# A change to a kernel

A Trainium2 kernel in raw Bass. Each change is traced through the code before it is run; then its result is given, and at the end why.

## The inputs

From the reference program:

~~~python
kernel_name = 'mk_decoder_preln_d1_seqx_r8_495d3c'
~~~

The reference program's inputs, by name, type and shape:

~~~text
x: float32 [4, 256, 256]
ctx_512: float32 [4, 256, 64]
L0_attn_Wqkv: float32 [768, 256]
L0_attn_Wout: float32 [256, 256]
L0_xattn_Wq: float32 [64, 64]
L0_xattn_Wk: float32 [64, 64]
L0_xattn_gamma_raw: float32 []
L0_ffn_gate_w: float32 [256, 64]
L0_ffn_bias: float32 [64]
L0_ffn_w_gate: float32 [64, 256, 96]
L0_ffn_w_up: float32 [64, 256, 96]
L0_ffn_w_down: float32 [64, 96, 256]
L0_ffn_ws_gate: float32 [256, 96]
L0_ffn_ws_up: float32 [256, 96]
L0_ffn_ws_down: float32 [96, 256]
~~~

## The kernel

This version passes the check below. Parts that the changes do not touch are left out, as marked.

~~~python
from contextlib import ExitStack
import numpy as np
import concourse.bass as bass
from concourse import mybir
F32 = mybir.dt.float32
BF16 = mybir.dt.bfloat16
I32 = mybir.dt.int32
ALU = mybir.AluOpType
ACT = mybir.ActivationFunctionType
AX = mybir.AxisListType.X
P = 128
B, S, E = 4, 256, 256
T = B * S
NT = T // P
TPB = S // P
H, D = 16, 16
DC = 64
HC = 4
TOPA = max(1, int(S * 0.3))
NE, KE, FF = 64, 6, 96
# ... lines 21 to 25 left out
EPG = 8
PPG = EPG // 2
NSM = NE // EPG
# ... lines 29 to 60 stand in the diff
    return AREAS[area].index(name)
def decoder_kernel(nc, x, cosT, sinT, ctxT, wxT, wqkvT, woT, gamma, gate_w, bias, w_gu, w_dn, ws_gu, ws_dn, out):
    qk_dram = nc.dram_tensor("qk_parts", [B, 3, 2 * E, S], BF16, kind="Internal").ap()
    x3_dram = nc.dram_tensor("moe_input", [T, E], F32, kind="Internal").ap()
    z_dram = nc.dram_tensor("expert_rows", [T * 8, E], F32, kind="Internal").ap()
    with ExitStack() as ctx:
# ... lines 67 to 72 left out
        res = sb("res", [P, NT, E])
        x3 = sb("x3", [P, NT, E])
        x3T = sb("x3T", [P, 2, T])
        adj = sb("adj", [P, NT, S])
        ring = sb("ring", [P, RP, 2, 2, 2, FF])
# ... lines 78 to 99 left out
        def cut(phase, *shape, dt=F32):
            n = int(np.prod(shape))
            words = n if dt != BF16 else (n + 1) // 2
            a = arena[:, at[phase]:at[phase] + words]
            at[phase] += words
            pass
            if dt != F32:
                a = a.bitcast(dt)
            names = "abcde"[:len(shape)]
            if len(shape) > 1:
                a = a.rearrange(f"p ({' '.join(names)}) -> p {' '.join(names)}",
                                **{k: v for k, v in zip(names[1:], shape[1:])})
            return a
        AT = "attention"
        wqkv = cut(AT, 2, 3 * E)
        wo = cut(AT, 2, E)
        cosb = cut(AT, S)
        sinb = cut(AT, S)
        masks = cut(AT, P, dt=BF16)
        sel = cut(AT, H, P, dt=BF16)
        xn = cut(AT, 2, TPB, E)
        xnT = cut(AT, 2, 2, S)
# ... lines 122 to 129 stand in the diff
        nmp = cut(AT, TPB, P, dt=BF16)
        nmT = cut(AT, S, dt=BF16)
        prob = cut(AT, 6, 1024)
        oT = cut(AT, 4, S)
        otok = cut(AT, TPB, E)
        onT = cut(AT, 2, S)
        rec = cut(AT, TPB, H)
        mix = otok
        simS = cut(AT, NT, S)
        work = cut(AT, 2, S)
        best = cut(AT, 2, 8)
        ctxs = prob[:, 0, :]
        wx = prob[:, 1, 0:2 * P].rearrange("p (a b) -> p a b", a=2)
# ... lines 143 to 184 left out
        unit = pb("unit", [P, 2, 1024])
        proj = pb("proj", [P, 1024])
        gen = pb("gen", [P, 512])
        outp = pb("outp", [P, 512])
        genb = gen[:, :].bitcast(BF16)
        x_in = [sem(f"x_in{b}") for b in range(B)]
        ctx_in, gamma_in, rope_in, wqkv_in, wo_in, moe_in = (sem(n) for n in ("ctx_in", "gamma_in", "rope_in", "wqkv_in", "wo_in", "moe_in"))
        parts_out = [sem(f"parts_out{b}") for b in range(B)]
        stack_in = [sem(f"stack_in{b}") for b in range(B)]
        x3_out = sem("x3_out")
        z_zeroed = sem("z_zeroed")
        ring_in = [sem(f"ring_in{i}") for i in range(RP)]
# ... lines 197 to 201 left out
        full = {a: sem(f"{a}_full") for a in AREAS}
        free = {"gen": sem("gen_free"), "proj": sem("proj_free"), "out": sem("out_free"),
                "unit": [sem("unit_free0"), sem("unit_free1")]}
        ident_ready, pads_ready, const_ready, order_ready, pick_ready, vals_init = (
            sem(n) for n in ("ident_ready", "pads_ready", "const_ready", "order_ready", "pick_ready", "vals_init"))
        zero_ready = sem("zero_ready")
        gamma_sig = sem("gamma_sig")
        var_ready, rstd_ready = sem("var_ready"), sem("rstd_ready")
        xn_ready, shuffled, sin_done, roped, part0, rest_ready, part1, part2 = (
            sem(n) for n in ("xn_ready", "shuffled", "sin_done", "roped", "part0", "rest_ready", "part1", "part2"))
        shift_ready, prob_ready, sim_ready, adj_half, adj_row = (
            sem(n) for n in ("shift_ready", "prob_ready", "sim_ready", "adj_half", "adj_row"))
        x3_ready = sem("x3_ready")
# ... lines 215 to 222 left out
        def filled(eng, area, name):
            eng.wait_ge(full[area], nth(area, name) + 1)
        def emptied(eng, area, name):
            n = nth(area, name)
            if area == "unit":
                eng.wait_ge(free["unit"][n % 2], n // 2 + 1)
            else:
                eng.wait_ge(free[area], n + 1)
# ... lines 231 to 238 left out
        def _(sp):
            xv = x.rearrange("(t p) e -> p t e", p=P)
            sp.dma_start(ctxs[0:DC, :], ctxT).then_inc(ctx_in, 16)
            sp.dma_start(wx[0:DC, :, 0:DC], wxT.rearrange("a k n -> k a n")).then_inc(ctx_in, 16)
            sp.dma_start(res[:, 0:TPB, :], xv[:, 0:TPB, :]).then_inc(x_in[0], 16)
            sp.dma_start(wqkv, wqkvT.rearrange("(c p) n -> p c n", p=P)).then_inc(wqkv_in, 16)
            sp.dma_start(cosb, cosT).then_inc(rope_in, 16)
            sp.dma_start(sinb, sinT).then_inc(rope_in, 16)
            sp.dma_start(gam[:, 0:1], gamma.to_broadcast((P, 1))).then_inc(gamma_in, 16)
            for b in range(1, B):
                sp.dma_start(res[:, TPB * b:TPB * b + TPB, :], xv[:, TPB * b:TPB * b + TPB, :]).then_inc(x_in[b], 16)
            sp.dma_start(wo, woT.rearrange("(c p) n -> p c n", p=P)).then_inc(wo_in, 16)
            sp.dma_start(gatew[:, :, :], gate_w.rearrange("(c p) n -> p c n", p=P)).then_inc(moe_in, 16)
            sp.dma_start(wsgu[:, :, :], ws_gu.rearrange("(c p) n -> p c n", p=P)).then_inc(moe_in, 16)
            sp.dma_start(wsdn[:, :], ws_dn).then_inc(moe_in, 16)
            sp.dma_start(biasb[:, :], bias.to_broadcast((P, NE))).then_inc(moe_in, 16)
# ... lines 255 to 283 stand in the diff
                sp.wait_ge(y_full, p - RP + 1)
                ring_fill(p)
            for s in range(NX):
                sp.wait_ge(scattered[s], 16 * (NP // NX))
            zv = z_dram.rearrange("(t p k) n -> t p k n", p=P, k=8)
            ov = out.rearrange("(t p) e -> t p e", p=P)
            def rows_in(t):
                sp.dma_start(zin[:, t % NZ], zv[t, :, 0:KE, :]).then_inc(z_in[t % NZ], 16)
            for t in range(NZ):
                rows_in(t)
            for t in range(NT):
                sp.wait_ge(fin_ready, t + 1)
                sp.dma_start(ov[t], fin[:, t % NZ]).then_inc(out_done[t % NZ], 16)
                if t + NZ < NT:
                    rows_in(t + NZ)
            for s in range(NZ):
                sp.wait_ge(out_done[s], 16 * (NT // NZ))
        @block.tensor
        def _(pe):
            mm = nc.tensor.matmul
            def claim(area, name):
                n = nth(area, name)
                if area == "unit":
                    if n >= 2:
                        pe.wait_ge(free["unit"][n % 2], n // 2)
                elif n >= 1:
                    pe.wait_ge(free[area], n)
            def context_projection(m):
                claim("proj", ("QT", 0) if m == 0 else ("KT", 0))
                if m == 0:
                    pe.wait_ge(pads_ready, 1)
                    pe.wait_ge(ctx_in, 32)
                for n in range(2):
                    last = mm(proj[:, n * 512:(n + 1) * 512], wx[:, m, :], ctxs[:, n * 512:(n + 1) * 512], start=True, stop=True)
                last.then_inc(full["proj"], 1)
            def similarity():
                emptied(pe, "proj", ("KT", 0))
                for u in range(2):
                    for j in range(4):
                        t = 4 * u + j
# ... lines 324 to 330 stand in the diff
                for c in range(2):
# ... lines 332 to 337 stand in the diff
                for m in range(4):
# ... lines 339 to 344 stand in the diff
                last.then_inc(full["gen"], 1)
            def s_unit(b, key):
                _, t, u = key
                claim("unit", (key, b))
                n = P * (t + 1)
# ... lines 350 to 356 stand in the diff
                _, kt, u = key
                claim("unit", (key, b))
                w = S - kt * P
# ... lines 360 to 366 stand in the diff
                key0, key1 = ("T", 0, hg), ("T", 1, hg // 2)
                order = T_UNITS
                pe.wait_ge(prob_ready, 6 * b + max(order.index(key0), order.index(key1)) + 1)
                if hg % 2 == 0:
                    claim("out", (hg // 2, b))
                c0 = (hg % 2) * S
                for j in range(4):
                    mm(outp[32 * j:32 * j + 32, c0:c0 + S], vaug[:, b % 3, 0, 4 * hg + j, :],
                       probs_at(key0)[:, j * S:(j + 1) * S], start=True, stop=False, tile_position=(0, 32 * j))
                for j in range(4):
                    k = (4 * hg + j) % 8
                    last = mm(outp[32 * j:32 * j + 32, c0 + P:c0 + S], vaug[:, b % 3, 1, 4 * hg + j, :],
# ... lines 379 to 437 stand in the diff
                    for c in range(2):
                        g = TPB * b + t
                        last = mm(gen[:, t * NE:(t + 1) * NE], x3T[:, c, g * P:(g + 1) * P], gatew[:, c, :], start=(c == 0), stop=(c == 1))
                last.then_inc(full["gen"], 1)
            def shared_in():
                for n in range(2):
                    claim("unit", ("sg", n))
                    for g in range(2):
                        for c in range(2):
                            last = mm(unit_at(("sg", n))[0:FF, g * 512:(g + 1) * 512], wsgu[:, c, g * FF:(g + 1) * FF], x3T[:, c, n * 512:(n + 1) * 512], start=(c == 0), stop=(c == 1))
# ... lines 448 to 485 left out
            def gate_up(p):
                pe.wait_ge(xt_free, p + 1)
                pe.wait_ge(ring_in[p % RP], 32 * (p // RP + 1))
                if p >= 2:
                    pe.wait_ge(hid_ready, p - 1)
                for c in range(2):
                    for e in range(2):
                        last = mm(unit[CP * e:CP * e + CP, 1, (p % 2) * 512:(p % 2) * 512 + 2 * FF], xgT[:, p % 2, c, CP * e:CP * (e + 1)],
                                  ring[:, p % RP, e, c].rearrange("p g f -> p (g f)"), start=(c == 0), stop=(c == 1), tile_position=(0, CP * e))
# ... lines 495 to 500 left out
            def down(p):
                pe.wait_ge(ht_free, p + 1)
                if p >= 2:
                    pe.wait_ge(y_free, p - 1)
                for e in range(2):
                    last = mm(proj[CP * e:CP * e + CP, (p % 2) * 512:(p % 2) * 512 + E], hidT[:, p % 2, CP * e:CP * (e + 1)],
# ... lines 507 to 514 stand in the diff
            positions()
            shared_out()
            slot_map(0)
            slot_map(1)
            emptied(pe, "unit", ("sd", 0))
            emptied(pe, "unit", ("sd", 1))
# ... lines 521 to 532 left out
        def _(sc):
            steps = [0]
            act_fn = nc.scalar.activation
            def link(ins):
                steps[0] += 1
                ins.then_inc(act_step, 1)
                sc.wait_ge(act_step, steps[0])
            def copy_ctx(name, dst):
                filled(sc, "proj", (name, 0))
                nc.scalar.copy(dst, proj[:, :]).then_inc(free["proj"], 1)
            def similarity():
                sc.wait_ge(gamma_in, 16)
                act_fn(gam[:, 1:2], gam[:, 0:1], ACT.Sigmoid).then_inc(gamma_sig, 1)
                for u in range(2):
                    filled(sc, "unit", ("sim", u))
# ... lines 548 to 567 stand in the diff
                filled(sc, "out", (half, b))
# ... lines 569 to 598 stand in the diff
            act_fn(score, logit[:, :, :], ACT.Sigmoid).then_inc(score_ready, 1)
            for n in range(2):
                filled(sc, "unit", ("sg", n))
                act_fn(ssh[0:FF, n * 512:(n + 1) * 512], unit_at(("sg", n))[0:FF, 0:512], ACT.Silu).then_inc(sh_act, 1)
            for p in range(NP + 3):
                if 0 <= p - 1 < NP:
                    q = p - 1
                    sc.wait_ge(gu_full, q + 1)
                    if q >= 2:
                        sc.wait_ge(hid_ready, q - 1)
                    act_fn(act[:, q % 2, :], unit[:, 1, (q % 2) * 512:(q % 2) * 512 + FF], ACT.Silu).then_inc(act_ready, 1)
                if 0 <= p - 3 < NP:
                    q = p - 3
                    sc.wait_ge(y_full, q + 1)
                    if q >= NX:
                        sc.wait_ge(scattered[q % NX], 16 * (q // NX))
                    act_fn(yrow[:, q % NX, :], proj[:, (q % 2) * 512:(q % 2) * 512 + E], ACT.Copy, scale=wslot[:, q:q + 1]).then_inc(y_free, 1)
        @block.gpsimd
        def _(gp):
            steps = [0]
            def link(ins):
                steps[0] += 1
                ins.then_inc(pool_step, 1)
                gp.wait_ge(pool_step, steps[0])
            pool = nc.gpsimd
            link(pool.memset(cexp[:, 0:1], -0.5))
            link(pool.memset(identf[:, :], 0.0))
            pool.affine_select(out=identf[:, :], in_=identf[:, :], compare_op=ALU.not_equal, fill=1.0,
                               base=0, pattern=[[-1, P]], channel_multiplier=1).then_inc(ident_ready, 1)
# ... lines 628 to 633 stand in the diff
                if kind == "ln2":
                    link(end)
                    end = pool.tensor_scalar(rstd[:, k, :], rstd[:, k, :], gam[:, 2:3], None, ALU.mult)
                end.then_inc(rstd_ready, 1)
            def constants():
                link(pool.tensor_copy(identb[:, :], identf[:, :]))
                link(pool.memset(masks, 0.0))
                link(pool.affine_select(out=masks, in_=masks, compare_op=ALU.is_ge, fill=NEG, base=0,
# ... lines 642 to 644 left out
                for j in range(3):
                    end = pool.affine_select(out=sel, in_=sel, compare_op=ALU.not_equal, fill=1.0, base=-16 * j,
                                             pattern=[[-1, H], [0, P]], channel_multiplier=1)
# ... lines 648 to 653 stand in the diff
                for u in range(2):
                    emptied(gp, "unit", ("sim", u))
                    half = adj[:, 4 * u:4 * u + 4, :].rearrange("p t s -> p (t s)")
                    pool.tensor_scalar(half, half, gam[:, 3:4], None, ALU.mult).then_inc(adj_half, 1)
                pool.memset(zero[:, :], 0.0).then_inc(zero_ready, 1)
            def moe_constants():
                link(pool.memset(tri[:, :], 1.0))
                link(pool.affine_select(out=tri[:, :], in_=tri[:, :], compare_op=ALU.is_ge, fill=0.0, base=-1,
                                        pattern=[[1, P]], channel_multiplier=-1))
                link(pool.memset(ones[:, :], 1.0))
                link(pool.iota(iotac[:, :, :], pattern=[[1, CAP], [0, NT]], base=0, channel_multiplier=0, allow_small_or_imprecise_dtypes=True))
                link(pool.memset(keep[:, :, :], 1.0))
# ... lines 666 to 696 stand in the diff
            emptied(gp, "gen", ("onT", B - 1))
            filled(gp, "gen", ("att", B - 1))
            link(pool.memset(gsum, NEG))
            pool.memset(selb[:, 0:NT - 1, :], 0.0).then_inc(pick_ready, 1)
            gp.wait_ge(pick_ready, 1)
# ... lines 702 to 706 left out
            gp.wait_ge(vals_init, 1)
            link(pool.memset(hidT, 0.0))
            pool.memset(hotbuf[:, :, :, CAP:CP, :].rearrange("p a e c t -> p (a e) (c t)"), 0.0).then_inc(vals_init, 1)
            def gather(p):
                gp.wait_ge(index_ready, p // PPG + 1)
                if p >= NX:
                    gp.wait_ge(xt_full, p - NX + 1)
                pool.indirect_dma_start(out=xg[:, p % NX, :], out_offset=None, in_=x3_dram,
                                        in_offset=bass.IndirectOffsetOnAxis(ap=toki[:, p:p + 1], axis=0)).then_inc(gathered[p % NX], 16)
            def scatter(p):
                gp.wait_ge(y_free, p + 1)
# ... lines 718 to 720 left out
            gp.wait_ge(x3_out, 16 * B)
            gp.wait_ge(z_zeroed, 16 * NT)
# ... lines 723 to 729 left out
        def _(ve):
# ... lines 731 to 738 left out
            def link(ins):
                need(mark(ins))
# ... lines 741 to 770 left out
            at_tile = [0]
            def fill(n):
                for _ in range(n):
                    at_tile[0] = max(at_tile[0], next(filler))
            def stats(kind, b, src):
                k = int(kind[2]) - 1
                if NORMS.index((kind, b)):
                    ve.wait_ge(var_ready, NORMS.index((kind, b)))
                ends = [mark(v.bn_stats(st6[:, t, :], src[:, t, :])) for t in range(TPB)]
                for t in range(TPB):
                    need(ends[t])
                    ins = v.bn_aggr(mv[:, k, t, :], st6[:, t, :])
                ins.then_inc(var_ready, 1)
            def normalise(dst, src, kind, b):
                k = int(kind[2]) - 1
                ve.wait_ge(rstd_ready, NORMS.index((kind, b)) + 1)
                for t in range(TPB):
                    ins = v.tensor_scalar(dst[:, t, :], src[:, t, :], mv[:, k, t, 0:1], rstd[:, k, t:t + 1], ALU.subtract, ALU.mult)
                return ins
# ... lines 790 to 810 stand in the diff
                    ve.wait_ge(part2, b)
# ... lines 812 to 841 stand in the diff
                    filled(ve, "gen", ("mT", b - 1))
                link(v.tensor_copy(nmp[:, :, 0:H], nmax))
# ... lines 844 to 857 stand in the diff
                if b >= 1:
# ... lines 859 to 880 stand in the diff
                link(v.tensor_tensor(tb, ls[:, :, 0:n], ls[:, :, n:2 * n], ALU.max))
                link(v.tensor_tensor(lo, ta, tb, ALU.max))
            def route():
                ve.wait_ge(pick_ready, 1)
                ve.wait_ge(score_ready, 1)
                link(v.tensor_tensor(sbias, score, biasb[:, :].unsqueeze(1).broadcast_to((P, NT, NE)), ALU.add))
# ... lines 887 to 929 left out
                v.tensor_scalar(vals[:, :, :, 2], rank, -1.0, None, ALU.add).then_inc(vals_ready, 1)
# ... lines 931 to 934 left out
                v.tensor_tensor(slot, gen[:, :].rearrange("p (t e) -> p e t", t=NT), selm.rearrange("p t e -> p e t"), ALU.add).then_inc(free["gen"], 1)
                ve.wait_ge(free["gen"], n + 1)
# ... lines 937 to 945 left out
            def shared_add():
                for n in range(2):
                    filled(ve, "unit", ("sd", n))
                    r = res[:, 4 * n:4 * n + 4, :].rearrange("p t e -> p (t e)")
                    v.tensor_tensor(r, r, unit_at(("sd", n)), ALU.add).then_inc(unit_free(("sd", n)), 1)
# ... lines 951 to 955 left out
            def indices(g):
# ... lines 957 to 963 left out
                link(v.tensor_tensor(tokf[:, o], info[:, o, :, 0], info[:, o, :, 1], ALU.add))
                v.tensor_copy(toki[:, cols], tokf[:, o])
                link(v.tensor_scalar(tmpf[:, o], info[:, o, :, 6], -16.0 * T, 16.0 * T, ALU.mult, ALU.add))
                link(v.scalar_tensor_tensor(rowf[:, o], tokf[:, o], 8.0, info[:, o, :, 2], ALU.mult, ALU.add))
                link(v.tensor_tensor(rowf[:, o], rowf[:, o], tmpf[:, o], ALU.add))
                link(v.tensor_copy(rowi[:, cols], rowf[:, o]))
# ... lines 970 to 981 stand in the diff
            one_hot(0)
            one_hot(1)
# ... lines 984 to 1006 left out
            for t in range(NT):
# ... lines 1008 to 1011 left out
                v.tensor_tensor(fin[:, t % NZ], fin[:, t % NZ], res[:, t, :], ALU.add).then_inc(fin_ready, 1)
# ... lines 1013 to 1019 left out
def kernel(x, ctx_512, L0_attn_Wqkv, L0_attn_Wout, L0_xattn_Wq, L0_xattn_Wk, L0_xattn_gamma_raw, L0_ffn_gate_w, L0_ffn_bias,
# ... lines 1021 to 1045 left out
    for name, arr in ins.items():
        arr = _np.ascontiguousarray(arr)
        arrays[f"in_{name}"] = arr
        args.append(nc.dram_tensor(f"in_{name}", arr.shape, _mybir.dt.from_np(arr.dtype), kind="ExternalInput").ap())
    args.append(nc.dram_tensor("out_0", (T, E), _mybir.dt.float32, kind="ExternalOutput").ap())
# ... lines 1051 to 1053 left out
~~~

## The check

Each version is built for the chip and then run in the instruction-level simulator with its race detector on. The run must end, and the outputs must be finite and agree with the reference within bounds. A version can fail by a data race, a semaphore race, a deadlock, NaN or inf, wrong values, a read of memory that it has not written, or a refusal by the build. The simulator fills memory that was never written with NaN and refuses most reads of bytes that still belong to an earlier tile. The race detector takes semaphore waits and drains, with what follows from them, as order. Queue order serves between TensorE's matmuls and transposes, except in the row-tile case below; on another engine it does not order a compute instruction's write after an earlier compute instruction's read, whatever the distance. It also counts as data races, when nothing orders them, two engines on one PSUM bank and 32-partition quadrant, reads included; two matmuls from different row tiles of one tiling mode into one bank and quadrant; and two Pool instructions in which different Q7 cores both read or both write the same 16 partitions, the cores being counted from each operand's start partition. A wait on an engine's compute instruction covers its earlier compute instructions. Most reads of SBUF or PSUM bytes last written under another tensor's name are refused, padding included.

## Change 1, to the kernel above

~~~diff
--- before.py
+++ after.py
@@ -29,32 +29,45 @@
 RP = 8
 NX = 8
 NZ = 4
-FILL_START, FILL_PROJ, FILL_SIN, FILL_MAX, FILL_D = 8, 8, 5, 3, 3
+FILL = {"U0": 2, "U1": 2, "U2": 2, "U3": 2, "U4": 2, "U5": 2, ("A2b", 0): 4, ("A1b", 1): 3, ("A2a", 1): 8, ("A2b", 1): 5, ("U0", 0): 25, "D2": 3}
 EPS = 1e-5
 NEG = -1e30
 TERMS_Q = (0, 0, 0, 1, 1, 2)
 TERMS_K = (0, 1, 2, 0, 1, 0)
 KT = len(TERMS_Q) * D
-STAGES = [("X0", 0), ("A1", 0), ("X1", 0), ("A2", 0), ("X2", 0), ("A1", 1), ("A2", 1), ("M", 0), ("A1", 2), ("A2", 2),
-          ("M", 1), ("D1", 0), ("A1", 3), ("D2", 0), ("A2", 3), ("D3", 0),
-          ("M", 2), ("D1", 1), ("D2", 1), ("D3", 1), ("M", 3), ("D1", 2), ("D2", 2), ("D3", 2),
-          ("M", 4), ("D1", 3), ("D2", 3), ("D3", 3)]
+BETWEEN = {
+    0: [[], [("A1a", 2)], [("A1b", 2)], [("A1c", 2), ("A1d", 2)], [("A2a", 2)], [("A2b", 2)], [("A2c", 2), ("A1a", 3)], [("A2d", 2)]],
+    1: [[("A1b", 3)], [("A1c", 3)], [("A2a", 3)], [("A2b", 3)], [("A2c", 3)], [("A2d", 3)], [], []],
+    2: [[("A1d", 3)], [("D1a", 0), ("D1b", 0)], [("D1c", 0)], [("D1d", 0)], [("D1e", 0)], [("D2", 0)], [("D3a", 0)], []],
+    3: [[("D3b", 0)], [("D1a", 1), ("D1b", 1)], [("D1c", 1)], [("D1d", 1)], [("D1e", 1)], [("D2", 1)], [("D3a", 1)], []],
+    4: [[("D3b", 1)], [("D1a", 2), ("D1b", 2)], [("D1c", 2)], [("D1d", 2)], [("D1e", 2)], [("D2", 2), ("D1a", 3)], [("D3a", 2)],
+        [("D3b", 2), ("D1b", 3), ("D1c", 3), ("D1d", 3), ("D1e", 3), ("D2", 3), ("D3a", 3), ("D3b", 3)]],
+}
+STEPS = [("A1a", 0), ("X0", 0), ("A1b", 0), ("A1c", 0), ("X1", 0), ("A2a", 0), ("A1d", 0), ("X2", 0), ("A1a", 1), ("A2b", 0), ("A1b", 1), ("A2c", 0),
+         ("A1c", 1), ("A2d", 0), ("A1d", 1), ("A2a", 1), ("A2b", 1), ("A2c", 1), ("A2d", 1)]
+for _m, _extra in BETWEEN.items():
+    STEPS += [("MT", _m)] + _extra[0]
+    for _n in range(6):
+        STEPS += [(f"U{_n}", _m)] + _extra[_n + 1]
+    STEPS += [("MS", _m), ("ME", _m)] + _extra[7]
 S_UNITS = [("S", 0, 0), ("S", 0, 1), ("S", 1, 0), ("S", 1, 1), ("S", 1, 2), ("S", 1, 3)]
 T_UNITS = [("T", 1, 0), ("T", 0, 0), ("T", 0, 1), ("T", 1, 1), ("T", 0, 2), ("T", 0, 3)]
 AREAS = {"gen": [], "proj": [], "unit": [], "out": []}
+USES = {"A1b": ("gen", "xnT"), "A1d": ("gen", "v"), "D1a": ("gen", "aT"), "D1d": ("gen", "onT"), "D1e": ("gen", "att"),
+        "D3a": ("gen", "x3T"), "D3b": ("gen", "lg"), "X0": ("proj", "QT"), "X1": ("proj", "KT"), "A1c": ("proj", "qk"), "D1b": ("proj", "otok")}
 NORMS = []
-for _st, _b in STAGES:
-    AREAS["gen"] += [(_n, _b) for _n in {"A1": ["xnT", "v"], "D1": ["aT", "onT", "att"], "D3": ["x3T", "lg"]}.get(_st, [])]
-    AREAS["proj"] += [(_n, _b) for _n in {"X0": ["QT"], "X1": ["KT"], "A1": ["qk"], "D1": ["otok"]}.get(_st, [])]
-    NORMS += {"A1": [("ln1", _b)], "D1": [("ln2", _b)], "D2": [("ln3", _b)]}.get(_st, [])
+for _st, _b in STEPS:
+    if _st in USES:
+        AREAS[USES[_st][0]].append((USES[_st][1], _b))
+    NORMS += {"A1a": [("ln1", _b)], "D1e": [("ln2", _b)], "D2": [("ln3", _b)]}.get(_st, [])
     if _st == "X2":
         AREAS["unit"] += [("sim", 0), ("sim", 1)]
-    if _st == "M":
-        if _b >= 1:
-            AREAS["gen"] += [("mT", _b - 1)]
-            AREAS["out"] += [(0, _b - 1), (1, _b - 1)]
-        for _n in range(6):
-            AREAS["unit"] += [(T_UNITS[_n], _b - 1)] * (_b >= 1) + [(S_UNITS[_n], _b)] * (_b < B)
+    if _st == "MT" and _b >= 1:
+        AREAS["gen"] += [("mT", _b - 1)]
+        AREAS["out"] += [(0, _b - 1), (1, _b - 1)]
+    if _st[0] == "U":
+        _n = int(_st[1])
+        AREAS["unit"] += [(T_UNITS[_n], _b - 1)] * (_b >= 1) + [(S_UNITS[_n], _b)] * (_b < B)
 AREAS["gen"] += ["pos"]
 AREAS["unit"] += [("sg", 0), ("sg", 1), ("sd", 0), ("sd", 1)]
 def nth(area, name):
@@ -122,8 +135,9 @@
         qkc = cut(AT, 4, S)
         qks = cut(AT, 4, S)
         parts = cut(AT, 3, 4, S, dt=BF16)
-        qst = cut(AT, 2, H, S, dt=BF16)
-        kst = cut(AT, 2, H, S, dt=BF16)
+        late = ring[:, RP - 6:].rearrange("p r e c g f -> p (r e c g f)")[:, 0:H * S].bitcast(BF16).rearrange("p (a h s) -> p a h s", a=2, h=H)
+        qst = [cut(AT, H, S, dt=BF16), cut(AT, H, S, dt=BF16), late[:, 0]]
+        kst = [cut(AT, H, S, dt=BF16), cut(AT, H, S, dt=BF16), late[:, 1]]
         vaug = cut(AT, 3, TPB, H, 32)
         nmax = cut(AT, TPB, H)
         nmr = cut(AT, TPB, H)
@@ -255,29 +269,31 @@
             def ring_fill(p):
                 sp.dma_start(ring[:, p % RP].rearrange("p e c g f -> p (e c g f)"), w_gu[p]).then_inc(ring_in[p % RP], 16)
                 sp.dma_start(ring_dn[0:FF, p % RP].rearrange("p e n -> p (e n)"), w_dn[p]).then_inc(ring_in[p % RP], 16)
-            later = {("A2", 1): range(0, 2), ("A2", 2): range(2, 4), ("A2", 3): range(4, 6), ("D3", 1): range(6, RP)}
-            for stage, b in STAGES:
-                if stage == "A2":
+            later = {("A2d", 1): range(0, 1), ("A2d", 2): range(1, RP - 6), ("D3a", 1): range(RP - 6, RP)}
+            for stage, b in STEPS:
+                if stage == "A2d":
                     for j, ready in enumerate((part0, part1, part2)):
                         sp.wait_ge(ready, b + 1)
                         sp.dma_start(qk_dram[b, j].rearrange("(c p) s -> p c s", p=P), parts[:, j]).then_inc(parts_out[b], 16)
                     sp.wait_ge(parts_out[b], 48)
-                    if b >= 2:
-                        filled(sp, "unit", (T_UNITS[-1], b - 2))
+                    if b >= 3:
+                        filled(sp, "unit", (T_UNITS[-1], b - 3))
                     for dst, terms, off in ((qst, TERMS_Q, 0), (kst, TERMS_K, E)):
                         for n, m in ((0, 3), (3, 2), (5, 1)):
                             for i in range(n, n + m):
                                 src = qk_dram[b, terms[i], off:off + E, :].rearrange("(h d) s -> d h s", d=D)
-                                sp.dma_start(dst[i * D:(i + 1) * D, b % 2], src).then_inc(stack_in[b], 16)
+                                sp.dma_start(dst[b % 3][i * D:(i + 1) * D], src).then_inc(stack_in[b], 16)
                     if b == 1:
                         sp.wait_ge(zero_ready, 1)
                         zv = z_dram.rearrange("(t p k) n -> t p k n", p=P, k=8)
                         for t in range(NT):
                             sp.dma_start(zv[t, :, 0:KE, :], zero[:, :].unsqueeze(1).broadcast_to((P, KE, E))).then_inc(z_zeroed, 16)
-                if stage == "D3":
+                if stage == "D3a":
                     sp.wait_ge(x3_ready, b + 1)
                     sp.dma_start(x3_dram.rearrange("(t p) e -> p t e", p=P)[:, TPB * b:TPB * b + TPB, :],
                                  x3[:, TPB * b:TPB * b + TPB, :]).then_inc(x3_out, 16)
+                if (stage, b) == ("D3a", 1):
+                    filled(sp, "unit", (T_UNITS[-1], 2))
                 for p in later.get((stage, b), ()):
                     ring_fill(p)
             for p in range(RP, NP):
@@ -324,7 +340,7 @@
                         b = t // TPB
                         last = mm(unit[:, u, j * S:(j + 1) * S], cq[:, t * P:(t + 1) * P], ck[:, b * S:(b + 1) * S], start=True, stop=True)
                     last.then_inc(full["unit"], 1)
-            def stage_a(b):
+            def transpose_norm(b):
                 claim("gen", ("xnT", b))
                 pe.wait_ge(ident_ready, 1)
                 pe.wait_ge(xn_ready, b + 1)
@@ -332,6 +348,7 @@
                     for t in range(TPB):
                         last = nc.tensor.transpose(gen[:, (2 * c + t) * P:(2 * c + t + 1) * P], xn[:, b % 2, t, c * P:(c + 1) * P], identf[:, :])
                 last.then_inc(full["gen"], 1)
+            def project_qk(b):
                 emptied(pe, "gen", ("xnT", b))
                 pe.wait_ge(wqkv_in, 16)
                 claim("proj", ("qk", b))
@@ -339,6 +356,8 @@
                     for c in range(2):
                         last = mm(proj[:, m * S:(m + 1) * S], wqkv[:, c, m * P:(m + 1) * P], xnT[:, b % 2, c, :], start=(c == 0), stop=(c == 1))
                 last.then_inc(full["proj"], 1)
+            def project_v(b):
+                claim("gen", ("v", b))
                 for t in range(TPB):
                     for c in range(2):
                         last = mm(gen[:, t * E:(t + 1) * E], xnT[:, b % 2, c, t * P:(t + 1) * P], wqkv[:, c, 2 * E:3 * E], start=(c == 0), stop=(c == 1))
@@ -350,7 +369,7 @@
                 for j in range(1024 // n):
                     h = 1024 // n * u + j
                     area = unit_at((key, b))[:, j * n:(j + 1) * n]
-                    mm(area, qst[0:KT, b % 2, h, t * P:(t + 1) * P], kst[0:KT, b % 2, h, 0:n], start=True, stop=False)
+                    mm(area, qst[b % 3][0:KT, h, t * P:(t + 1) * P], kst[b % 3][0:KT, h, 0:n], start=True, stop=False)
                     last = mm(area[:, n - P:n], identb[:, :], masks, start=False, stop=True)
                 last.then_inc(full["unit"], 1)
             def t_unit(b, key):
@@ -360,7 +379,7 @@
                 for j in range(1024 // w):
                     h = 1024 // w * u + j
                     area = unit_at((key, b))[:, j * w:(j + 1) * w]
-                    mm(area, kst[0:KT, b % 2, h, kt * P:(kt + 1) * P], qst[0:KT, b % 2, h, kt * P:S], start=True, stop=False)
+                    mm(area, kst[b % 3][0:KT, h, kt * P:(kt + 1) * P], qst[b % 3][0:KT, h, kt * P:S], start=True, stop=False)
                     last = mm(area, sel[:, h, :], nmT[:, kt * P:S], start=False, stop=True)
                 last.then_inc(full["unit"], 1)
             def pv(b, hg):
@@ -379,59 +398,69 @@
                               probs_at(key1)[:, k * P:(k + 1) * P], start=False, stop=True, tile_position=(0, 32 * j))
                 if hg % 2 == 1:
                     last.then_inc(full["out"], 1)
-            def stage_m(b):
+            def shifts_turned(b):
                 if b >= 1:
                     claim("gen", ("mT", b - 1))
                     pe.wait_ge(shift_ready, b)
                     for t in range(TPB):
                         last = nc.tensor.transpose(genb[:, t * P:(t + 1) * P], nmp[:, t, :], identb[:, :])
                     last.then_inc(full["gen"], 1)
-                    emptied(pe, "gen", ("mT", b - 1))
                 else:
                     pe.wait_ge(const_ready, 1)
-                if b < B:
-                    pe.wait_ge(stack_in[b], 16 * 2 * len(TERMS_Q))
-                for n in range(6):
+            def units(n):
+                def step(b):
+                    if n == 0 and b >= 1:
+                        emptied(pe, "gen", ("mT", b - 1))
+                    if n == 0 and b < B:
+                        pe.wait_ge(stack_in[b], 16 * 2 * len(TERMS_Q))
                     if b >= 1:
                         t_unit(b - 1, T_UNITS[n])
                     if b < B:
                         s_unit(b, S_UNITS[n])
                     if b >= 1 and n >= 3:
                         pv(b - 1, n - 3)
+                return step
+            def last_outputs(b):
                 if b >= 1:
                     pv(b - 1, 3)
-            def stage_d1(b):
+            def adjacency_turned(b):
                 claim("gen", ("aT", b))
                 pe.wait_ge(adj_row, b + 1)
                 for i in range(TPB):
                     for j in range(TPB):
                         last = nc.tensor.transpose(gen[:, i * S + j * P:i * S + (j + 1) * P], adj[:, TPB * b + j, i * P:(i + 1) * P], identf[:, :])
                 last.then_inc(full["gen"], 1)
+            def heads_by_token(b):
                 claim("proj", ("otok", b))
                 emptied(pe, "out", (1, b))
                 for t in range(TPB):
                     for hg in range(4):
                         last = nc.tensor.transpose(proj[:, (4 * t + hg) * P:(4 * t + hg + 1) * P], oT[:, hg, t * P:(t + 1) * P], identf[:, :])
                 last.then_inc(full["proj"], 1)
+            def heads_by_dim(b):
                 claim("gen", ("onT", b))
                 emptied(pe, "proj", ("otok", b))
                 for c in range(2):
                     for t in range(TPB):
                         last = nc.tensor.transpose(gen[:, (2 * c + t) * P:(2 * c + t + 1) * P], otok[:, t, c * P:(c + 1) * P], identf[:, :])
                 last.then_inc(full["gen"], 1)
+            def project_out(b):
+                claim("gen", ("att", b))
                 emptied(pe, "gen", ("onT", b))
                 pe.wait_ge(wo_in, 16)
                 for t in range(TPB):
                     for c in range(2):
                         last = mm(gen[:, t * E:(t + 1) * E], onT[:, c, t * P:(t + 1) * P], wo[:, c, :], start=(c == 0), stop=(c == 1))
                 last.then_inc(full["gen"], 1)
-            def stage_d3(b):
+            def transpose_x3(b):
                 claim("gen", ("x3T", b))
                 pe.wait_ge(x3_ready, b + 1)
                 for c in range(2):
                     for t in range(TPB):
                         last = nc.tensor.transpose(gen[:, (2 * c + t) * P:(2 * c + t + 1) * P], x3[:, TPB * b + t, c * P:(c + 1) * P], identf[:, :])
                 last.then_inc(full["gen"], 1)
+            def router(b):
+                claim("gen", ("lg", b))
                 emptied(pe, "gen", ("x3T", b))
                 pe.wait_ge(moe_in, 64)
                 for t in range(TPB):
@@ -507,8 +536,10 @@
                               ring_dn[:, p % RP, e, :], start=True, stop=True, tile_position=(0, CP * e))
                 last.then_inc(y_full, 1)
             run = {"X0": lambda b: context_projection(0), "X1": lambda b: context_projection(1), "X2": lambda b: similarity(),
-                   "A1": stage_a, "M": stage_m, "D1": stage_d1, "D3": stage_d3}
-            for stage, b in STAGES:
+                   "A1b": transpose_norm, "A1c": project_qk, "A1d": project_v, "MT": shifts_turned, "ME": last_outputs,
+                   "D1a": adjacency_turned, "D1b": heads_by_token, "D1d": heads_by_dim, "D1e": project_out,
+                   "D3a": transpose_x3, "D3b": router, **{f"U{n}": units(n) for n in range(6)}}
+            for stage, b in STEPS:
                 if stage in run:
                     run[stage](b)
             shared_in()
@@ -548,20 +579,22 @@
                     nc.scalar.copy(simS[:, 4 * u:4 * u + 4, :].rearrange("p t s -> p (t s)"), unit[:, u, :]).then_inc(sim_ready, 1)
                     act_fn(adj[:, 4 * u:4 * u + 4, :].rearrange("p t s -> p (t s)"), unit[:, u, :], ACT.Sigmoid,
                            scale=1.0 / (HC * (DC // HC) ** 0.5)).then_inc(free["unit"][u], 1)
-            def stage_a1(b):
+            def norm_dims(b):
                 filled(sc, "gen", ("xnT", b))
                 nc.scalar.copy(xnT[:, b % 2].rearrange("p c s -> p (c s)"), gen[:, :]).then_inc(free["gen"], 1)
+            def values(b):
                 filled(sc, "gen", ("v", b))
                 if b == 0:
-                    sc.wait_ge(pads_ready, 1)
+                    sc.wait_ge(pads_ready, 2)
                 if b >= 3:
                     filled(sc, "out", (1, b - 3))
                 nc.scalar.copy(vaug[:, b % 3, :, :, 0:D], gen[:, :].rearrange("p (t h d) -> p t h d", t=TPB, h=H)).then_inc(free["gen"], 1)
-            def stage_a2(b):
+            def first_part(b):
                 sc.wait_ge(roped, b + 1)
                 if b >= 1:
                     sc.wait_ge(parts_out[b - 1], 48)
                 nc.scalar.copy(parts[:, 0], qkc).then_inc(part0, 1)
+            def second_part(b):
                 sc.wait_ge(rest_ready, b + 1)
                 nc.scalar.copy(parts[:, 1], qkc).then_inc(part1, 1)
             def head_outputs(b, half):
@@ -569,30 +602,36 @@
                 if b >= 1:
                     filled(sc, "proj", ("otok", b - 1))
                 nc.scalar.copy(oT[:, 2 * half:2 * half + 2, :].rearrange("p g s -> p (g s)"), outp[:, :]).then_inc(free["out"], 1)
-            def stage_m(b):
-                if b == 0:
-                    return
-                b = b - 1
-                for n, key in enumerate(T_UNITS):
+            def exponentials(n):
+                def step(m):
+                    if m == 0:
+                        return
+                    b = m - 1
+                    key = T_UNITS[n]
                     filled(sc, "unit", (key, b))
                     if b == 0 and n == 0:
                         filled(sc, "unit", ("sim", 1))
                     if b >= 1 and n == 0:
                         filled(sc, "out", (1, b - 1))
                     act_fn(prob[:, n, :], unit_at((key, b)), ACT.Exp, scale=D ** -0.5).then_inc(unit_free((key, b)), 1)
-                head_outputs(b, 0)
-                head_outputs(b, 1)
-            def stage_d1(b):
+                return step
+            def both_outputs(m):
+                if m >= 1:
+                    head_outputs(m - 1, 0)
+                    head_outputs(m - 1, 1)
+            def output_dims(b):
                 filled(sc, "gen", ("onT", b))
                 nc.scalar.copy(onT.rearrange("p c s -> p (c s)"), gen[:, :]).then_inc(free["gen"], 1)
-            def stage_d3(b):
+            def x3_dims(b):
                 filled(sc, "gen", ("x3T", b))
                 nc.scalar.copy(x3T[:, :, b * S:(b + 1) * S], gen[:, :].rearrange("p (c s) -> p c s", c=2)).then_inc(free["gen"], 1)
+            def logits(b):
                 filled(sc, "gen", ("lg", b))
                 nc.scalar.copy(logit[:, TPB * b:TPB * b + TPB, :], gen[:, 0:TPB * NE].rearrange("p (t e) -> p t e", t=TPB)).then_inc(free["gen"], 1)
             run = {"X0": lambda b: copy_ctx("QT", cq), "X1": lambda b: copy_ctx("KT", ck), "X2": lambda b: similarity(),
-                   "A1": stage_a1, "A2": stage_a2, "M": stage_m, "D1": stage_d1, "D3": stage_d3}
-            for stage, b in STAGES:
+                   "A1b": norm_dims, "A1d": values, "A2b": first_part, "A2d": second_part, "ME": both_outputs,
+                   "D1d": output_dims, "D3a": x3_dims, "D3b": logits, **{f"U{n}": exponentials(n) for n in range(6)}}
+            for stage, b in STEPS:
                 if stage in run:
                     run[stage](b)
             emptied(sc, "gen", ("lg", B - 1))
@@ -628,6 +667,8 @@
             gp.wait_ge(ident_ready, 1)
             def inverse_root(kind, b):
                 gp.wait_ge(var_ready, NORMS.index((kind, b)) + 1)
+                if NORMS.index((kind, b)):
+                    gp.wait_ge(rstd_ready, NORMS.index((kind, b)))
                 k = int(kind[2]) - 1
                 link(pool.tensor_scalar(srs[:, :], mv[:, k, :, 1], EPS, None, ALU.add))
                 end = pool.tensor_tensor(rstd[:, k, :], srs[:, :], cexp[:, 0:1].broadcast_to((P, TPB)), ALU.pow)
@@ -648,6 +689,7 @@
                     if j < 2:
                         link(end)
                 end.then_inc(const_ready, 1)
+            def gamma_constants():
                 gp.wait_ge(gamma_sig, 1)
                 link(pool.tensor_scalar(gam[:, 2:3], gam[:, 1:2], -1.0, 1.0, ALU.mult, ALU.add))
                 link(pool.tensor_scalar(gam[:, 3:4], gam[:, 1:2], 0.5, None, ALU.mult))
@@ -666,31 +708,39 @@
                 link(pool.memset(keep[:, :, 0:1], 0.0))
                 pool.memset(ring_dn[FF:P].rearrange("p a e n -> p (a e n)"), 0.0).then_inc(order_ready, 1)
                 gp.wait_ge(order_ready, 1)
-            def stage_a2(b):
+            def times_sin(b):
                 gp.wait_ge(shuffled, b + 1)
                 gp.wait_ge(rope_in, 32)
                 pool.tensor_tensor(qks, qks, sinb.unsqueeze(1).broadcast_to((P, 4, S)), ALU.mult).then_inc(sin_done, 1)
+            def first_rest(b):
                 if b >= 1:
                     gp.wait_ge(part0, b + 1)
                     pool.tensor_tensor(qkc, qkc, parts[:, 0], ALU.subtract).then_inc(rest_ready, 1)
+            def third_part(b):
                 gp.wait_ge(part1, b + 1)
                 pool.tensor_tensor(parts[:, 2], qkc, parts[:, 1], ALU.subtract).then_inc(part2, 1)
+                if b == 1:
+                    gamma_constants()
+                if b == 2:
+                    moe_constants()
+            def norm1(b):
+                inverse_root("ln1", b)
                 if b == 0:
                     constants()
-                if b == 2:
-                    moe_constants()
-            def stage_m(b):
-                if b == 0:
-                    return
-                for n, key in enumerate(T_UNITS):
-                    emptied(gp, "unit", (key, b - 1))
+            def causal(n):
+                def step(m):
+                    if m == 0:
+                        return
+                    key = T_UNITS[n]
+                    emptied(gp, "unit", (key, m - 1))
                     w = S - key[1] * P
                     v = prob[:, n, :].rearrange("p (h q) -> p h q", q=w)[:, :, 0:P]
                     pool.affine_select(out=v, in_=v, compare_op=ALU.is_ge, fill=0.0, base=0,
                                        pattern=[[0, 1024 // w], [1, P]], channel_multiplier=-1).then_inc(prob_ready, 1)
-            run = {"A1": lambda b: inverse_root("ln1", b), "A2": stage_a2, "M": stage_m,
-                   "D1": lambda b: inverse_root("ln2", b), "D2": lambda b: inverse_root("ln3", b)}
-            for stage, b in STAGES:
+                return step
+            run = {"A1a": norm1, "A2a": times_sin, "A2c": first_rest, "A2d": third_part,
+                   "D1e": lambda b: inverse_root("ln2", b), "D2": lambda b: inverse_root("ln3", b), **{f"U{n}": causal(n) for n in range(6)}}
+            for stage, b in STEPS:
                 if stage in run:
                     run[stage](b)
             gp.wait_ge(x3_ready, B)
@@ -790,21 +840,26 @@
             def pads():
                 v.memset(ctxs[DC:P, :], 0.0)
                 v.memset(wx[DC:P, :, :], 0.0)
-                v.memset(wx[0:DC, :, DC:P], 0.0)
+                v.memset(wx[0:DC, :, DC:P], 0.0).then_inc(pads_ready, 1)
+            def value_pads():
                 link(v.memset(vaug.rearrange("p a t h d -> p (a t h d)"), 0.0))
                 v.memset(vaug[:, :, :, :, D:D + 1].rearrange("p a t h o -> p (a t h) o"), 1.0).then_inc(pads_ready, 1)
-            def stage_a1(b):
+            def rows_of(b):
+                return res[:, TPB * b:TPB * b + TPB, :]
+            def adj_of(b):
+                return adj[:, TPB * b:TPB * b + TPB, :]
+            def norm1_stats(b):
                 ve.wait_ge(x_in[b], 16)
-                src = res[:, TPB * b:TPB * b + TPB, :]
-                stats("ln1", b, src)
                 if b >= 1:
-                    fill(3)
+                    ve.wait_ge(xn_ready, b)
+                stats("ln1", b, rows_of(b))
+            def norm1(b):
                 if b >= 2:
                     filled(ve, "gen", ("xnT", b - 2))
-                normalise(xn[:, b % 2], src, "ln1", b).then_inc(xn_ready, 1)
-                if b >= 1:
-                    fill(FILL_PROJ)
-            def stage_a2(b):
+                normalise(xn[:, b % 2], rows_of(b), "ln1", b).then_inc(xn_ready, 1)
+                if b == 0:
+                    value_pads()
+            def rope_products(b):
                 filled(ve, "proj", ("qk", b))
                 ve.wait_ge(rope_in, 32)
                 if b >= 1:
@@ -812,30 +867,35 @@
                 pv = proj[:, :].rearrange("p (m s) -> p m s", m=4)
                 v.stream_shuffle(qks.rearrange("p m s -> p (m s)"), proj[:, :], [i ^ 1 for i in range(32)]).then_inc(shuffled, 1)
                 v.tensor_tensor(qkc, pv, cosb.unsqueeze(1).broadcast_to((P, 4, S)), ALU.mult).then_inc(free["proj"], 1)
-                if b >= 1:
-                    fill(FILL_SIN)
+            def rope_sum(b):
                 ve.wait_ge(sin_done, b + 1)
                 emptied(ve, "proj", ("qk", b))
                 v.tensor_tensor(qkc, qkc, qks, ALU.add).then_inc(roped, 1)
+            def first_rest(b):
                 if b == 0:
                     ve.wait_ge(part0, 1)
                     v.tensor_tensor(qkc, qkc, parts[:, 0], ALU.subtract).then_inc(rest_ready, 1)
-            def stage_m(b):
+            def shifts_turned(b):
                 if b >= 1:
                     filled(ve, "gen", ("mT", b - 1))
                     if b >= 2:
                         filled(ve, "unit", (T_UNITS[-1], b - 2))
                     v.tensor_copy(nmT, genb[:, 0:S]).then_inc(free["gen"], 1)
-                if b == B:
-                    return
-                for key in S_UNITS:
+            def maxima(i):
+                def step(b):
+                    if b == B:
+                        return
+                    key = S_UNITS[i]
                     _, t, u = key
                     n = P * (t + 1)
                     c = 1024 // n
-                    fill(FILL_MAX)
                     filled(ve, "unit", (key, b))
                     v.tensor_reduce(nmax[:, t, c * u:c * u + c], unit_at((key, b)).rearrange("p (h k) -> p h k", k=n), axis=AX,
                                     op=ALU.max, negate=True).then_inc(unit_free((key, b)), 1)
+                return step
+            def shift_parts(b):
+                if b == B:
+                    return
                 emptied(ve, "unit", (S_UNITS[-1], b))
                 emptied(ve, "unit", (S_UNITS[-2], b))
                 if b >= 1:
@@ -844,14 +904,10 @@
                 link(v.tensor_tensor(nmr, nmax, nmp[:, :, 0:H], ALU.subtract))
                 link(v.tensor_copy(nmp[:, :, H:2 * H], nmr))
                 v.tensor_tensor(nmp[:, :, 2 * H:3 * H], nmr, nmp[:, :, H:2 * H], ALU.subtract).then_inc(shift_ready, 1)
-            def stage_d1(b):
-                while at_tile[0] < TPB * (b + 1):
-                    fill(1)
-                rows = res[:, TPB * b:TPB * b + TPB, :]
-                a = adj[:, TPB * b:TPB * b + TPB, :]
+            def add_transposed(b):
                 filled(ve, "gen", ("aT", b))
-                v.tensor_tensor(a, a, gen[:, :].rearrange("p (t e) -> p t e", t=TPB), ALU.add).then_inc(free["gen"], 1)
-                fill(FILL_D)
+                v.tensor_tensor(adj_of(b), adj_of(b), gen[:, :].rearrange("p (t e) -> p t e", t=TPB), ALU.add).then_inc(free["gen"], 1)
+            def head_average(b):
                 filled(ve, "proj", ("otok", b))
                 ov = proj[:, :].rearrange("p (t h d) -> p t h d", t=TPB, d=32)
                 link(v.reciprocal(rec, ov[:, :, :, D]))
@@ -859,22 +915,18 @@
                     filled(ve, "gen", ("onT", b - 1))
                 v.tensor_tensor(otok.rearrange("p t (h d) -> p t h d", d=D), ov[:, :, :, 0:D],
                                 rec.unsqueeze(3).broadcast_to((P, TPB, H, D)), ALU.mult).then_inc(free["proj"], 1)
-                fill(FILL_D + 4)
+            def attention_residual(b):
                 filled(ve, "gen", ("att", b))
-                v.tensor_tensor(rows, rows, gen[:, :].rearrange("p (t e) -> p t e", t=TPB), ALU.add).then_inc(free["gen"], 1)
+                v.tensor_tensor(rows_of(b), rows_of(b), gen[:, :].rearrange("p (t e) -> p t e", t=TPB), ALU.add).then_inc(free["gen"], 1)
                 emptied(ve, "gen", ("att", b))
-                stats("ln2", b, rows)
-            def stage_d2(b):
-                rows = res[:, TPB * b:TPB * b + TPB, :]
-                a = adj[:, TPB * b:TPB * b + TPB, :]
-                fill(FILL_D)
-                link(normalise(mix, rows, "ln2", b))
-                link(v.tensor_tensor(mix, mix, a, ALU.add))
-                link(v.tensor_tensor(rows, rows, mix, ALU.add))
-                stats("ln3", b, rows)
-            def stage_d3(b):
-                fill(FILL_D)
-                normalise(x3[:, TPB * b:TPB * b + TPB, :], res[:, TPB * b:TPB * b + TPB, :], "ln3", b).then_inc(x3_ready, 1)
+                stats("ln2", b, rows_of(b))
+            def mixing(b):
+                link(normalise(mix, rows_of(b), "ln2", b))
+                link(v.tensor_tensor(mix, mix, adj_of(b), ALU.add))
+                link(v.tensor_tensor(rows_of(b), rows_of(b), mix, ALU.add))
+                stats("ln3", b, rows_of(b))
+            def moe_input(b):
+                normalise(x3[:, TPB * b:TPB * b + TPB, :], rows_of(b), "ln3", b).then_inc(x3_ready, 1)
             def top2(hi, lo, hs, ls, ta, tb, n):
                 link(v.tensor_tensor(hi, hs[:, :, 0:n], hs[:, :, n:2 * n], ALU.max))
                 link(v.tensor_tensor(ta, hs[:, :, 0:n], hs[:, :, n:2 * n], ALU.min))
@@ -970,12 +1022,16 @@
                 link(v.tensor_tensor(tmpf[:, o], info[:, o, :, 3], info[:, o, :, 4], ALU.add))
                 v.tensor_tensor(wslot[:, cols], tmpf[:, o], info[:, o, :, 5], ALU.add).then_inc(index_ready, 1)
             pads()
-            run = {"A1": stage_a1, "A2": stage_a2, "M": stage_m, "D1": stage_d1, "D2": stage_d2, "D3": stage_d3}
-            for stage, b in STAGES:
+            run = {"A1a": norm1_stats, "A1b": norm1, "A2a": rope_products, "A2b": rope_sum, "A2c": first_rest,
+                   "MT": shifts_turned, "MS": shift_parts, "D1a": add_transposed, "D1c": head_average, "D1e": attention_residual,
+                   "D2": mixing, "D3a": moe_input, **{f"U{n}": maxima(n) for n in range(6)}}
+            for stage, b in STEPS:
+                if stage == "D1a":
+                    while at_tile[0] < TPB * (b + 1):
+                        fill(1)
                 if stage in run:
+                    fill(FILL.get((stage, b), FILL.get(stage, 0)))
                     run[stage](b)
-                if (stage, b) == ("X2", 0):
-                    fill(FILL_START)
             shared()
             route()
             shared_add()
~~~

### Trace

1. The hunks in order, without judgement.
- Constants: `FILL_*` become a `FILL` dict, and `STAGES` becomes the finer `STEPS`. `AREAS` (gen, proj, unit, out) and `NORMS` are rebuilt from it.
- Buffers: `qst`/`kst` go from two slots to three. Slot 2 is `late`, a bf16 view of `ring[:, RP-6:]`.
- SP: stacks use `b % 3` and wait on unit `b - 3`. Ring fills move to A2d 1, A2d 2 and D3a 1, the last behind a wait.
- PE: stages are split, and `project_v`, `project_out` and `router` gain a gen claim.
- ACT: stages are split, and `values(0)` waits `pads_ready` 2.
- Pool: a `rstd_ready` wait is added, `constants` runs after the first ln1, and `gamma_constants` runs after part 2 of b=1.
- VE: `value_pads` is split off, `norm1_stats` waits `xn_ready`, and fills come from the table.

2. Size of `late`. A ring slot is 2*2*2*96 = 768 fp32 words, so six slots hold 4608. The slice takes 16*256 = 4096 words, or 8192 bf16, which equals 2*16*256. It fits. The other two slots keep the old arena total of 4096 words each for `qst` and `kst`. The bytes carry the name `ring` for both uses, and matmuls read only `0:KT` = 96 partitions, which the twelve stack DMAs fill.

3. Does a ring load land on live `late` bytes? `late` occupies ring slots 2..7 and only b=2 uses it. Early fills are `range(0, 1)` and `range(1, RP - 6)` = slot 1. Slots 2..7 load at D3a 1, behind `filled(sp, "unit", (T_UNITS[-1], 2))`. That is the last score unit of b=2, in m=3 at U5. The S units of b=2 came earlier on PE, and PE completes matmuls in order. D3a 1 stands after U5 in `BETWEEN[3]`, so SP waits for no later step. Closed.

4. Slot reuse at b=3. Slot 0 last served b=0, whose T units end in m=1 at U5. SP reaches A2d 3 after U4 of m=1 and waits one step ahead. PE at U5 of m=1 needs only stack_in[1], already issued, so SP is released. PE needs stack_in[3] only at U0 of m=3. The wait is `b - 3`, matching the three slots.

5. Area orders by hand.
- proj is QT, qk0, KT, qk1, qk2, qk3, otok0, and so on. PE at X1 claims free >= 2, which needs VE `rope_products(0)` at A2a 0. That needs qk0 full and `rope_in`, nothing after X1. ACT and VE both increment `free["proj"]`, but each fill first claims all earlier frees, so increments cannot swap.
- gen around m=1 and m=2 is mT0, xnT3, mT1, v3, aT0, onT0, att0, x3T0. Each engine meets them in that order, and the new claims separate xnT from v, onT from att and x3T from lg.

6. Does v3, moved to m=2, read stale operands? It reads `xnT[:, 1]`, written for b=3 at A1b 3; no later batch writes that slot. ACT writes `vaug[:, 0]` after `filled(sc, "out", (1, 0))`, filled at ME of m=1. xnT slot reuse at b=2 follows ACT's wait on v0, and at b=3 its wait on v1.

7. Norm state. NORMS runs ln1 for 0, 1, 2, 3, then ln2 0, ln3 0 and onward, the same on VE and Pool. Could `mv[:, 0]` be overwritten while `normalise(b-1)` reads it? `ve.wait_ge(xn_ready, b)` closes that, and Pool's `rstd[:, 0]` write follows through `var_ready`. `st6` is guarded by the `var_ready` wait in `stats`. `srs` is shared by Pool calls, and the new `rstd_ready` wait orders its rewrite. For k=2, D3a 2 precedes D2 3, and D2's first `link` covers that read before `stats("ln3", 3)`.

8. Pads. `pads` signals 1 after three memsets, and PE's first projection waits for that. `value_pads` signals 2 in A1b 0. ACT waits 2 before writing vaug at A1d 0, after A1b 0. VE does not wait for that ACT copy. Closed.

9. Rope chain. For b>=1 VE waits `part2 >= b` before rewriting qks and qkc. A2d 0 precedes A2a 1, A2d 1 precedes A2a 2, and A2d 2 precedes A2a 3. parts[:, 0] waits `parts_out[b-1]`, issued by SP at A2d of b-1. parts[:, 2] inherits that order through part0 and part1.

10. D stages against `mix = otok`. D2 b rewrites otok after att b is full, so PE has read otok. `head_average(b+1)` follows D2 b in STEPS, including D1c 3 after D2 2, and D2's links cover the reads. `head_outputs(b)` waits otok b-1: at ME of m=4 it needs otok 2, issued after U0 of m=4. `heads_by_token(3)` comes after ME 4. No backward wait appears.

11. T probabilities. PE `pv` at U3, U4, U5 and ME needs 2, 3, 5 and 6 units. Pool has passed U1, U2, U4 and U5 respectively. Pool's D1e 0 after U3 of m=2 waits for VE, which waits for PE's D1e 0 at the same place. Those dependencies point backward or to the same step.

12. The later `gamma_constants`. It runs on Pool at A2d 1, behind part1 >= 2. That chain goes back to rope_sum(1) on VE, before which 4+3+8+5 = 20 filler steps are traced. If one of those 20 waits on `adj_half`, the engines deadlock. The filler body is left out. `work` and `best` have two slots and `adj_row` counts batches of two tiles. With TOPA = 76 there are ten rounds of eight, so a pair of interleaved tiles would take about 40 steps before it needs the halved adjacency. The next 25 steps, at U0 of m=0, come after A2d 1. This remains open but leans safe.

13. Can the filler run dry? D1a 3 forces eight tiles, then 2 (U5, m=4) and 3 (D2 3) more are drawn. The passing version drew 3+7+3+3 = 16 after its own force, so 5 extra draws are covered.

14. `zero_ready` now comes from `gamma_constants`. SP waits for it at A2d 1 after its stack DMAs, and Pool gets there after `part2`, needing only gamma_sig and the sim units. `gam[:, 2:3]` is first used at D1e 0, after its link. Const data: PE waits `const_ready` at MT 0, and VE's first nmp write follows PE's S units.

15. Weighing. No race or cycle follows from the printed lines. The riskiest new access is the ring load over `late`, closed by `filled(sp, "unit", (T_UNITS[-1], 2))`. The remaining doubt is a hang if the unseen filler needs `adj_half` within 20 steps. The forecast is a pass.

Verdict before the run: it passes the check (chance of passing: 76 in 100).

### Result

The version deadlocked.

~~~text
DeadlockException: Deadlock detected!
simulate(): machine quiescent with 42 timeline(s) still parked — deadlock:
  core 0 I-160: parked on SemWait { wait: SyncWait { sync_type: semaphore, id: 187, ant_name: Some("x3_ready"), wait_mode: sem_ge_imm, wait_value: Some(2), wait_reg: None }, receive_overhead_ns: 0 }
  core 0 I-2260: parked on SemWait { wait: SyncWait { sync_type: semaphore, id: 155, ant_name: Some("gen_full"), wait_mode: sem_ge_imm, wait_value: Some(14), wait_reg: None }, receive_overhead_ns: 8 }
  core 0 I-2652: parked on SemWait { wait: SyncWait { sync_type: semaphore, id: 162, ant_name: Some("unit_free0"), wait_mode: sem_ge_imm, wait_value: Some(17), wait_reg: None }, receive_overhead_ns: 35 }
  core 0 I-3374: parked on SemWait { wait: SyncWait { sync_type: semaphore, id: 155, ant_name: Some("gen_full"), wait_mode: sem_ge_imm, wait_value: Some(15), wait_reg: None }, receive_overhead_ns: 11 }
  core 0 I-846: parked on SemWait { wait: SyncWait { sync_type: semaphore, id: 161, ant_name: Some("out_free"), wait_mode: sem_ge_imm, wait_value: Some(3), wait_reg: None }, receive_overhead_ns: 29 }
[cut]
~~~

## Trying a fix

A cycle between TensorE and ScalarE around `U5` of m=2. `out` runs (0,0), (1,0), (0,1), (1,1), so `out_free` 3 is the claim of `pv(1, 2)` in `U5`. Only `head_outputs(1, 0)` raises it to 3, and that stands in `ME`. `BETWEEN[2]` puts `("D3a", 0)` before `ME`, where ScalarE waits for x3T 0, `gen_full` 14, which TensorE issues after `U5`. The others follow: VectorE wants mT 2 (`gen_full` 15), Pool the first T unit of m=3 (`unit_free0` 17), SP `x3_ready` 2. `D3a` 1 and 2 repeat the slip in m=3 and m=4. ScalarE must empty half 0 before any `D3a`. Doing so inside its `U5` step cures all three and keeps `BETWEEN`.

~~~diff
--- before.py
+++ after.py
@@ -615,8 +615,9 @@
                         filled(sc, "out", (1, b - 1))
                     act_fn(prob[:, n, :], unit_at((key, b)), ACT.Exp, scale=D ** -0.5).then_inc(unit_free((key, b)), 1)
+                    if n == 5:
+                        head_outputs(b, 0)
                 return step
             def both_outputs(m):
                 if m >= 1:
-                    head_outputs(m - 1, 0)
                     head_outputs(m - 1, 1)
             def output_dims(b):
~~~

Half 0 is filled by `pv(b, 1)` in `U4`, and for b >= 1 the copy also waits for otok b-1, issued after `U1` of the same m. Both precede `U5`, so no forward wait arises. Half 1 stays in `ME`, whose only producer is `pv(b, 3)`. The order of `out` frees and the `oT` guard are unchanged. The remaining risk is a race or hang in the later stages, which this deadlock kept from running. Chance of passing: 83 in 100.

The patched version passed the check.

The pass confirms that emptying half 0 in `U5` breaks the cycle, and the check found no second fault behind it; the patched version was not run on a chip. The patch cures the fault without a new wait and gives up only half 0's place in `ME`. The forecast errs twice: `D1b` b-1 is issued after `U0`, since `_extra[_n + 1]` follows `U_n`, and `pv(b, 2)` also writes half 1.

## Why change 1 failed

The rule comes from the code: each engine meets its waits in its own program order, so the free that a claim needs must not stand behind a wait for work that the claimer issues later. The same semaphore waits would hang a chip (not run). The earlier kernel had the same claim, but ACT's `stage_m` called both `head_outputs` with no D stage in between.

The trace in hindsight. Step 10 went wrong: "No backward wait appears." It checked what `head_outputs` waits for (otok b-1) but not who waits for what it frees. Step 5 listed the proj and gen orders and never the out order, and step 11 checked only `prob_ready` for `pv`. The claim of `("out", 1, b)` at U5 was visited by no step. Step 4 is false for the same reason where it says that PE at U5 of m=1 "needs only stack_in[1]": PE also claims its unit areas there, and `pv(0, 2)` waits for `out_free` 1, which ACT raises in ME. Step 15's "No race or cycle follows from the printed lines" rests on that gap.

At m=1 the entry after U5 is empty, so ACT reaches ME and the claim of (1, 0) at U5 passes. That is why the hang first shows at m=2.

The filler doubt of step 12 is not the fault. The parked waits lie at m=2 and later, past A2d 1, and the patched version keeps that filler order.

To carry over. When coarse stages are split and other work is interleaved, find for every claim of a shared area the step at which the other engine frees it. Then check that nothing ahead of that free in the other engine's program order waits, directly or through a third engine, for something the claimer issues after the claim.
